# A change to a kernel

A Trainium2 kernel in Tile for eight cores. Each change is traced through the code before it is run; then its result is given, and at the end why.

## The inputs

From the reference program:

~~~python
kernel_name = 'mk_hybrid_d1_jaxref_r4_30c344'
~~~

The reference program's inputs, by name, type and shape, before any split over the cores:

~~~text
L0_attn_a_x: bfloat16 [16, 1024, 256]
L0_attn_a_log_Lam_real: bfloat16 [64]
L0_attn_a_Lam_imag: bfloat16 [64]
L0_attn_a_B_real: bfloat16 [64, 256]
L0_attn_a_B_imag: bfloat16 [64, 256]
L0_attn_a_C_real: bfloat16 [256, 64]
L0_attn_a_C_imag: bfloat16 [256, 64]
L0_attn_a_D: bfloat16 [256]
L0_attn_a_log_dt: bfloat16 [1]
L0_attn_a_W_out: bfloat16 [256, 256]
L0_attn_a_b_out: bfloat16 [256]
L0_attn_b_Wqkv: bfloat16 [256, 768]
L0_attn_b_bqkv: bfloat16 [768]
L0_attn_b_Wproj: bfloat16 [256, 256]
L0_attn_b_bproj: bfloat16 [256]
L0_ffn_cn_w1: bfloat16 [256, 256]
L0_ffn_cn_b1: bfloat16 [256]
L0_ffn_cn_w2: bfloat16 [256, 128]
L0_ffn_cn_b2: bfloat16 [128]
L0_ffn_cn_w3: bfloat16 [128, 64]
L0_ffn_cn_b3: bfloat16 [64]
L0_ffn_cn_w4: bfloat16 [64, 1]
L0_ffn_cn_b4: bfloat16 [1]
L0_ffn_gc_w1: bfloat16 [256, 128]
L0_ffn_gc_b1: bfloat16 [128]
L0_ffn_gc_w2: bfloat16 [128, 64]
L0_ffn_gc_b2: bfloat16 [64]
L0_ffn_gc_w3: bfloat16 [64, 1]
L0_ffn_gc_b3: bfloat16 [1]
L0_ffn_adaptive_range: bfloat16 [1]
~~~

## The kernel

This version passes the check below.

~~~python
import math
from contextlib import ExitStack, nullcontext
import concourse.bass as bass
import concourse.tile as tile
from concourse import mybir
BF = mybir.dt.bfloat16
F32 = mybir.dt.float32
I32 = mybir.dt.int32
ALU = mybir.AluOpType
ACT = mybir.ActivationFunctionType
EPS = 1e-5
NB = 2
NBLK = 8
T = 1024
C = 256
def input_shard_spec():
    return {"L0_attn_a_x": (("core_a", "core_b", "hbm"), None, None)}
BANKS = [
    [(0, 0, 512, 0)],
    [(0, 512, 512, 0)],
    [(1, 128, 512, 0)],
    [(1, 640, 384, 0), (7, 896, 128, 384)],
    [(2, 256, 512, 0)],
    [(2, 768, 256, 0), (6, 768, 256, 256)],
    [(3, 384, 512, 0)],
    [(3, 896, 128, 0), (5, 640, 384, 128)],
    [(4, 512, 512, 0)],
]
DIAG = {0: 0, 2: 0, 4: 0, 6: 0, 8: 0, 3: 384, 5: 256, 7: 128}
def _locate(kb, qb):
    q = qb * 128
    for bank, segs in enumerate(BANKS):
        for k, q0, n, off in segs:
            if k == kb and q0 <= q < q0 + n:
                return bank, off + q - q0
    raise AssertionError
def kernel(tc: tile.TileContext, ins: dict, outs: list) -> None:
    nc = tc.nc
    out = outs[0]
    A = {k[len("L0_"):]: v[:] for k, v in ins.items()}
    es = ExitStack()
    with es:
        P1 = es.enter_context(tc.sbuf_pool(name="persist", bufs=1))
        W1 = es.enter_context(tc.sbuf_pool(name="work", bufs=1))
        W2 = es.enter_context(tc.sbuf_pool(name="ptiles", bufs=2))
        PS = es.enter_context(tc.psum_pool(name="ps", bufs=1))
        count = [0]
        class Env:
            def __init__(self, bigs, smalls, accs=()):
                self.bigs, self.smalls, self.accs = bigs, smalls, accs
                self.nb = self.ns = 0
            def tile(self, shape, dt, bank):
                count[0] += 1
                nm = f"acc{count[0]}"
                return PS.tile(shape, dt, name=nm, tag=nm, offset=bank * 2048)
            def bank(self):
                self.nb += 1
                return self.tile([128, 512], F32, self.bigs[self.nb % len(self.bigs)])
            def pair(self):
                self.nb += 1
                return self.tile([128, 1024], F32, self.bigs[self.nb % len(self.bigs)])
            def acc(self):
                return self.tile([128, 1024], F32, self.accs[0])
            def small(self, dt=F32):
                self.ns += 1
                return self.tile([128, 512 if dt == F32 else 1024], dt, self.smalls[self.ns % len(self.smalls)])
        EP = Env([0], [4, 5, 6, 7])
        def wt(shape, dt, name, b):
            return W1.tile(shape, dt, name=f"{name}_{b}", tag=f"{name}_{b}")
        def pt(shape, dt, name):
            return P1.tile(shape, dt, name=name, tag=name)
        dma = nc.sync.dma_start
        dmg = nc.gpsimd.dma_start
        V = nc.vector
        G = nc.gpsimd
        S = nc.scalar
        MM = nc.tensor.matmul
        xb = pt([128, NB, NBLK, C], BF, "xb")
        x_in = A["attn_a_x"].rearrange("b (n p) d -> b p n d", p=128)
        col = lambda ap: ap.unsqueeze(1)
        lam = pt([128, 4], BF, "lam")
        setup = W2.tile([128, 9, 2, 512], BF, name="setup", tag="ptile")[:].rearrange("p a b c -> p (a b c)")
        wqkv = setup[:, 0:1536].rearrange("p (c s j d) -> p c s j d", c=2, s=3, j=16)
        wo = setup[:, 1536:2048].rearrange("p (c n) -> p c n", c=2)
        cri, ca, cb = (setup[:, 2048 + i * 256:2304 + i * 256].rearrange("p (c n) -> p c n", c=2) for i in range(3))
        woT = setup[:, 2816:3328].rearrange("p (c n) -> p c n", c=2)
        bri = setup[:, 3328:3584]
        S.dma_start(out=xb[:, 0, 0:4, :], in_=x_in[0][:, 0:4, :])
        for h in range(2):
            dma(out=lam[h * 64:h * 64 + 64, 1:2], in_=col(A["attn_a_Lam_imag"]))
        dma(out=lam[:, 2:3], in_=A["attn_a_log_dt"].partition_broadcast(128))
        S.dma_start(out=xb[:, 0, 4:8, :], in_=x_in[0][:, 4:8, :])
        for h in range(2):
            dma(out=lam[h * 64:h * 64 + 64, 0:1], in_=col(A["attn_a_log_Lam_real"]))
        dma(out=bri[0:64, :], in_=A["attn_a_B_real"][:, :])
        dma(out=bri[64:128, :], in_=A["attn_a_B_imag"][:, :])
        dma(out=wo, in_=A["attn_a_W_out"].rearrange("(c p) h -> p c h", p=128))
        dma(out=cri[:, :, 0:64], in_=A["attn_a_C_real"].rearrange("(c p) n -> p c n", p=128))
        dma(out=cri[:, :, 64:128], in_=A["attn_a_C_imag"].rearrange("(c p) n -> p c n", p=128))
        dvec = pt([128, 2], BF, "dvec")
        dma(out=dvec[:], in_=A["attn_a_D"].rearrange("(c p) -> p c", p=128))
        bmat = pt([128, 1, C], BF, "bmat")
        V.memset(bmat[:], 0.0)
        dma(out=bmat[0:1, 0, :], in_=A["attn_a_b_out"].unsqueeze(0))
        dma(out=xb[:, 1], in_=x_in[1])
        ident = pt([128, 128], BF, "ident")
        V.memset(ident[:], 1.0)
        ang = W2.tile([128, 4, T], F32, name="ang", tag="ptile")
        iot, u, v, hs = (ang[:, i] for i in range(4))
        G.iota(iot, pattern=[[1, T]], base=0, channel_multiplier=0,
               allow_small_or_imprecise_dtypes=True)
        G.affine_select(out=ident[:], in_=ident[:], pattern=[[1, 128]], compare_op=ALU.is_equal,
                        fill=0.0, base=0, channel_multiplier=-1)
        w1 = pt([128, 2, C], BF, "w1")
        dma(out=w1[:], in_=A["ffn_cn_w1"].rearrange("(c p) n -> p c n", p=128))
        w2 = pt([128, 2, 128], BF, "w2")
        dma(out=w2[:], in_=A["ffn_cn_w2"].rearrange("(c p) n -> p c n", p=128))
        w3 = pt([128, 64], BF, "w3")
        dma(out=w3[:], in_=A["ffn_cn_w3"][:, :])
        w4c = pt([128, 2], BF, "w4c")
        bias = pt([128, 12], BF, "bias")
        dma(out=bias[:, 0:2], in_=A["ffn_cn_b1"].rearrange("(c p) -> p c", p=128))
        dma(out=bias[:, 2:3], in_=col(A["ffn_cn_b2"]))
        for h in range(2):
            dma(out=bias[h * 64:h * 64 + 64, 3:4], in_=col(A["ffn_cn_b3"]))
            dma(out=w4c[h * 64:h * 64 + 64, 0:1], in_=A["ffn_cn_w4"][:, :])
        dma(out=bias[:, 4:5], in_=A["ffn_cn_b4"].partition_broadcast(128))
        g1 = pt([128, 2, 128], BF, "g1")
        dma(out=g1[:], in_=A["ffn_gc_w1"].rearrange("(c p) n -> p c n", p=128))
        g2 = pt([128, 64], BF, "g2")
        dma(out=g2[:], in_=A["ffn_gc_w2"][:, :])
        dma(out=bias[:, 5:6], in_=col(A["ffn_gc_b1"]))
        dma(out=bias[0:64, 6:7], in_=col(A["ffn_gc_b2"]))
        dma(out=w4c[0:64, 1:2], in_=A["ffn_gc_w3"][:, :])
        dma(out=bias[:, 7:8], in_=A["ffn_gc_b3"].partition_broadcast(128))
        dma(out=bias[:, 8:9], in_=A["ffn_adaptive_range"].partition_broadcast(128))
        dma(out=wqkv.rearrange("p c s j d -> p c (s j d)"),
            in_=A["attn_b_Wqkv"].rearrange("(c p) n -> p c n", p=128))
        wpj = pt([128, 4, C], BF, "wpj")
        V.memset(wpj[:], 0.0)
        for g in range(4):
            dma(out=wpj[32 * g:32 * g + 16], in_=A["attn_b_Wproj"].rearrange("(h g e) n -> g e h n", h=4, g=4)[g])
        dma(out=wpj[16:17, 0, :], in_=A["attn_b_bproj"].unsqueeze(0))
        bq32 = pt([32, 2, 16], BF, "bq32")
        V.memset(bq32[:], 0.0)
        bview = A["attn_b_bqkv"].rearrange("(s j d) -> s d j", s=3, d=16)
        dma(out=bq32[0:16, 0, :], in_=bview[0])
        dma(out=bq32[16:32, 0, :], in_=bview[2])
        dma(out=bq32[0:16, 1, :], in_=bview[1])
        sgn = pt([128, 2], F32, "sgn")
        V.memset(sgn[0:64, 0:1], 1.0)
        V.memset(sgn[64:128, 0:1], -1.0)
        V.tensor_scalar(sgn[:, 1:2], sgn[:, 0:1], -1.0, None, op0=ALU.mult)
        ones = pt([128, 128], BF, "ones")
        V.memset(ones[:], 1.0)
        omean = pt([128, 1], BF, "omean")
        V.memset(omean[:], 1.0 / 1024.0)
        negh = pt([128, NBLK], F32, "negh")
        V.memset(negh[:], -0.5)
        def ln_stats(src, st, hf):
            for i in range(4):
                V.bn_stats(st[:, i, :], src[:, hf * 4 + i, :])
        st0 = [wt([128, 4, 6], F32, f"bst{h}", 0) for h in range(2)]
        ln_stats(xb[:, 0], st0[0], 0)
        lf = pt([128, 16], F32, "lf")
        V.tensor_copy(lf[:, 1:3], lam[:, 1:3])
        dt_ = lf[:, 3:4]
        S.activation(dt_, lf[:, 2:3], ACT.Exp)
        V.tensor_tensor(lf[:, 7:8], lf[:, 1:2], dt_, op=ALU.mult)
        MAGIC = 12582912.0
        I2P = 1.0 / (2 * math.pi)
        C1, C2 = 6.28125, 2 * math.pi - 6.28125
        C2a = float(round(C2 * 2 ** 19) / 2 ** 19)
        C3 = C2 - C2a
        V.tensor_scalar(lf[:, 8:9], lf[:, 7:8], I2P, MAGIC, op0=ALU.mult, op1=ALU.add)
        V.tensor_scalar(lf[:, 8:9], lf[:, 8:9], -MAGIC, None, op0=ALU.add)
        V.scalar_tensor_tensor(lf[:, 9:10], lf[:, 8:9], -C1, lf[:, 7:8], op0=ALU.mult, op1=ALU.add)
        V.scalar_tensor_tensor(lf[:, 9:10], lf[:, 8:9], -C2a, lf[:, 9:10], op0=ALU.mult, op1=ALU.add)
        V.scalar_tensor_tensor(lf[:, 9:10], lf[:, 8:9], -C3, lf[:, 9:10], op0=ALU.mult, op1=ALU.add)
        V.tensor_scalar(lf[:, 10:11], lf[:, 9:10], I2P, None, op0=ALU.mult)
        V.tensor_copy(lf[:, 0:1], lam[:, 0:1])
        S.activation(lf[:, 4:5], lf[:, 0:1], ACT.Exp)
        V.tensor_tensor(lf[:, 5:6], lf[:, 4:5], dt_, op=ALU.mult)
        S.activation(lf[:, 6:7], lf[:, 5:6], ACT.Exp, scale=-1.0)
        sinT = pt([128, T], BF, "sinT")
        cosT = pt([128, T], BF, "cosT")
        V.tensor_scalar(u, iot, lf[:, 10:11], None, op0=ALU.mult)
        V.tensor_scalar(v, u, MAGIC, -MAGIC, op0=ALU.add, op1=ALU.add)
        V.tensor_tensor(u, u, v, op=ALU.subtract)
        S.activation(hs, u, ACT.Sin, scale=3.1415925)
        S.activation(sinT[:], u, ACT.Sin, scale=6.2831845)
        S.activation(v, hs, ACT.Square)
        ln_stats(xb[:, 0], st0[1], 1)
        bT = pt([128, 2, 128], BF, "bT")
        bTs = pt([128, 2, 128], BF, "bTs")
        ndt = lf[:, 11:12]
        V.tensor_scalar(ndt, dt_, -1.0, None, op0=ALU.mult)
        for c in range(2):
            ps = EP.small(BF)
            nc.tensor.transpose(ps[:, 0:128], bri[:, c * 128:(c + 1) * 128], ident[:])
            V.tensor_scalar(bT[:, c, :], ps[:, 0:128], dt_, None, op0=ALU.mult)
            V.tensor_scalar(bTs[:, c, 0:64], ps[:, 64:128], dt_, None, op0=ALU.mult)
            V.tensor_scalar(bTs[:, c, 64:128], ps[:, 0:64], ndt, None, op0=ALU.mult)
        V.tensor_scalar(cosT[:], v, -2.0, 1.0, op0=ALU.mult, op1=ALU.add)
        magT = lf[:, 6:7].to_broadcast([128, T])
        woD = pt([128, 2, C], BF, "woD")
        wAB = pt([128, 2, C], BF, "wAB")
        dv32 = pt([128, 2], F32, "dv32")
        def ssm_out_params(env):
            G.tensor_copy(dv32[:], dvec[:])
            G.tensor_copy(ca[:, :, 0:64], cri[:, :, 0:64])
            G.tensor_scalar(ca[:, :, 64:128], cri[:, :, 64:128], -1.0, None, op0=ALU.mult)
            G.tensor_scalar(cb[:, :, 0:64], cri[:, :, 64:128], -1.0, None, op0=ALU.mult)
            G.tensor_scalar(cb[:, :, 64:128], cri[:, :, 0:64], -1.0, None, op0=ALU.mult)
            for hc in range(2):
                ps = EP.small(BF)
                for oc in range(2):
                    nc.tensor.transpose(ps[:, oc * 128:(oc + 1) * 128], wo[:, oc, hc * 128:(hc + 1) * 128], ident[:])
                S.copy(woT[:, hc, :], ps[:, 0:256])
                S.activation(woD[:, hc, :], ps[:, 0:256], ACT.Copy, scale=dv32[:, hc:hc + 1])
            for i, cc in enumerate((ca, cb)):
                ps = EP.small()
                for hc in range(2):
                    MM(ps[:, 0:256], cc[:, hc, :], woT[:, hc, :], start=hc == 0, stop=hc == 1)
                S.copy(wAB[:, i, :], ps[:, 0:256])
        w4r = pt([128, 2, 128], BF, "w4r")
        g3r = pt([64, 128], BF, "g3r")
        w4f = pt([128, 2], F32, "w4f")
        bf = pt([128, 12], F32, "bf")
        cB = bf[:, 9:10]
        spos = pt([128, 128], BF, "spos")
        sneg = pt([128, 128], BF, "sneg")
        qvw = pt([128, 2, 16, 32], BF, "qvw")
        kw = pt([128, 2, 16, 32], BF, "kw")
        bqk = pt([128, 2, 16], F32, "bqk")
        rep = pt([32, 128], BF, "rep")
        def ffn_params():
            G.tensor_scalar(w1[64:128, 1, :], w1[64:128, 1, :], -1.0, None, op0=ALU.mult)
            G.tensor_copy(w4f[:, 0:1], w4c[:, 0:1])
            G.tensor_copy(w4f[0:64, 1:2], w4c[0:64, 1:2])
            G.tensor_copy(bf[:, 0:6], bias[:, 0:6])
            G.tensor_copy(bf[0:64, 6:7], bias[0:64, 6:7])
            G.tensor_copy(bf[:, 7:9], bias[:, 7:9])
            G.tensor_scalar(bf[:, 4:5], bf[:, 4:5], 0.5, None, op0=ALU.mult)
            G.tensor_scalar(bf[:, 7:8], bf[:, 7:8], 0.5, None, op0=ALU.mult)
            G.tensor_scalar(cB, bf[:, 8:9], 0.3, None, op0=ALU.mult)
            G.memset(w4r[:], 0.0)
            for h in range(2):
                r = slice(h * 64, h * 64 + 64)
                V.tensor_scalar(w4r[r, h, :], ones[r, :], w4f[r, 0:1], None, op0=ALU.mult)
            V.tensor_scalar(g3r[:], ones[0:64, :], w4f[0:64, 1:2], None, op0=ALU.mult)
            V.tensor_scalar(spos[:], ident[:], sgn[:, 0:1], None, op0=ALU.mult)
            V.tensor_scalar(sneg[:], ident[:], sgn[:, 1:2], None, op0=ALU.mult)
        def att_params():
            G.memset(kw[:], 0.0)
            for c in range(2):
                G.tensor_copy(qvw[:, c, :, 0:16], wqkv[:, c, 0])
                G.tensor_copy(qvw[:, c, :, 16:32], wqkv[:, c, 2])
                G.tensor_copy(kw[:, c, :, 0:16], wqkv[:, c, 1])
            for g in range(4):
                G.tensor_copy(rep[:, 32 * g:32 * g + 32], ident[0:32, 0:32])
            psb = EP.small()
            MM(psb[:, 0:32], rep[:], bq32[:].rearrange("p s j -> p (s j)"), start=True, stop=True)
            V.tensor_copy(bqk[:].rearrange("p s j -> p (s j)"), psb[:, 0:32])
            for b in range(NB):
                G.memset(vaug[b][:, :, :, :, 16:32], 1.0)
        def layernorm(src, xn, b, hf, eng="VG", st=None):
            n = 4
            if st is None:
                st = wt([128, n, 6], F32, f"bst{hf}", b)
                for i in range(n):
                    V.bn_stats(st[:, i, :], src[:, hf * n + i, :])
            t = wt([128, 8, n], F32, f"lnt{hf}", b)
            me, mo = st[:, :, 1], st[:, :, 4]
            V.tensor_tensor(t[:, 0], me, mo, op=ALU.subtract)
            V.tensor_tensor(t[:, 1], me, mo, op=ALU.add)
            V.tensor_tensor(t[:, 2], st[:, :, 2], st[:, :, 5], op=ALU.add)
            V.tensor_tensor(t[:, 3], t[:, 0], t[:, 0], op=ALU.mult)
            V.scalar_tensor_tensor(t[:, 4], t[:, 3], 64.0, t[:, 2], op0=ALU.mult, op1=ALU.add)
            V.tensor_scalar(t[:, 4], t[:, 4], 1.0 / 256.0, EPS, op0=ALU.mult, op1=ALU.add)
            G.tensor_tensor(t[:, 5], t[:, 4], negh[:, 0:n], op=ALU.pow)
            V.scalar_tensor_tensor(t[:, 6], t[:, 1], -0.5, t[:, 5], op0=ALU.mult, op1=ALU.mult)
            for i in range(n):
                e = eng[i % len(eng)]
                o, x = xn[:, hf * n + i, :], src[:, hf * n + i, :]
                if e == "S":
                    S.activation(o, x, ACT.Identity, scale=t[:, 5, i:i + 1], bias=t[:, 6, i:i + 1])
                else:
                    (V if e == "V" else G).tensor_scalar(o, x, t[:, 5, i:i + 1], t[:, 6, i:i + 1],
                                                         op0=ALU.mult, op1=ALU.add)
        def transposed(env, xn, dst, hf, sign=None, act=False):
            ps = env.small(BF)
            for c in range(2):
                for i in range(4):
                    nc.tensor.transpose(ps[:, c * 512 + i * 128:c * 512 + i * 128 + 128],
                                        xn[:, hf * 4 + i, c * 128:(c + 1) * 128], ident[:])
            d = dst[:, :, hf * 512:hf * 512 + 512]
            if sign is not None:
                V.tensor_copy(d[:, 0], ps[:, 0:512])
                V.tensor_scalar(d[:, 1], ps[:, 512:1024], sign, None, op0=ALU.mult)
            elif act:
                S.copy(d, ps[:].rearrange("p (c t) -> p c t", c=2))
            else:
                V.tensor_copy(d, ps[:].rearrange("p (c t) -> p c t", c=2))
        xr = pt([128, NB, NBLK, C], F32, "xr")
        x3 = pt([128, NB, NBLK, C], F32, "x3")
        def blocks(ap, blk, n=2):
            return ap[:, blk:blk + n, :].rearrange("p n d -> p (n d)")
        def ssm(env, b):
            xn = wt([128, NBLK, C], BF, "xn", b)
            xT = wt([128, 2, T], BF, "xT", b)
            v1 = wt([128, T], BF, "h10", b)
            v2 = wt([128, T], BF, "h11", b)
            z = wt([128, T], BF, "oq", b)
            for hf in range(2):
                layernorm(xb[:, b], xn, b, hf, eng="V" if b == 0 else "SG", st=st0[hf] if b == 0 else None)
                transposed(env, xn, xT, hf, act=b == 1)
            for hf in range(2):
                sl = slice(hf * 512, hf * 512 + 512)
                for w, tb, dst in ((bTs, sinT, v2), (bT, cosT, v1)):
                    ps = env.bank()
                    for c in range(2):
                        MM(ps[:], w[:, c, :], xT[:, c, sl], start=c == 0, stop=c == 1)
                    V.tensor_tensor(dst[:, sl], ps[:], tb[:, sl], op=ALU.mult)
            if b == 0:
                ssm_out_params(env)
            for hf in range(2):
                sl = slice(hf * 512, hf * 512 + 512)
                V.tensor_tensor(v1[:, sl], v1[:, sl], v2[:, sl], op=ALU.add)
                V.tensor_tensor_scan(z[:, sl], magT[:, sl], v1[:, sl], 0.0 if hf == 0 else z[:, 511:512],
                                     op0=ALU.mult, op1=ALU.add)
                V.tensor_tensor(v1[:, sl], z[:, sl], cosT[:, sl], op=ALU.mult)
                V.tensor_tensor(v2[:, sl], z[:, sl], sinT[:, sl], op=ALU.mult)
                for blk in range(hf * 4, hf * 4 + 4, 2):
                    ps = env.bank()
                    for i in range(2):
                        o = ps[:, i * 256:(i + 1) * 256]
                        sb = slice((blk + i) * 128, (blk + i) * 128 + 128)
                        MM(o, ones[:], bmat[:, 0, :], start=True, stop=False)
                        MM(o, ident[:], xb[:, b, blk + i, :], start=False, stop=False)
                        MM(o, xT[:, 0, sb], woD[:, 0, :], start=False, stop=False)
                        MM(o, xT[:, 1, sb], woD[:, 1, :], start=False, stop=False)
                        MM(o, v1[:, sb], wAB[:, 0, :], start=False, stop=False)
                        MM(o, v2[:, sb], wAB[:, 1, :], start=False, stop=True)
                    S.copy(blocks(xr[:, b], blk), ps[:])
        last = {}
        def after(key):
            return tc.issue_after(last[key].ins) if key in last else nullcontext()
        class Ffn:
            def __init__(self, env, b, res, dst, name, wait=None):
                self.env, self.b, self.res, self.dst, self.name, self.wait = env, b, res, dst, name, wait
                self.xn = wt([128, NBLK, C], BF, "xn", b)
                self.oq = wt([128, 2, T], BF, "oq", b)
                self.cA = None
            def norm(self, hf):
                layernorm(self.res, self.xn, self.b, hf)
                transposed(self.env, self.xn, self.oq, hf, sign=sgn[:, 0:1])
            def act(self, *args, **kw):
                with after(self.wait):
                    last[self.name] = S.activation(*args, **kw)
            def tiny(self, lhs, rhs, rows, func, bias, dst, scale=1.0):
                ps = self.env.bank()
                for n, (l, r) in enumerate(zip(lhs, rhs)):
                    MM(ps[0:rows, 0:1], l, r, start=n == 0, stop=n == len(lhs) - 1)
                self.act(dst, ps[0:rows, 0:1], func, bias=bias, scale=scale)
            def glob(self):
                b = self.b
                ps = self.env.bank()
                for c in range(2):
                    for i in range(NBLK):
                        MM(ps[:, c:c + 1], self.xn[:, i, c * 128:(c + 1) * 128], omean[:],
                           start=i == 0, stop=i == NBLK - 1)
                gm = wt([128, 2], BF, "gm", b)
                V.tensor_copy(gm[:], ps[:, 0:2])
                ga = wt([128, 1], BF, "ga", b)
                self.tiny([g1[:, c, :] for c in range(2)], [gm[:, c:c + 1] for c in range(2)], 128,
                          ACT.Gelu, bf[:, 5:6], ga[:])
                yield 0.5
                gb = wt([64, 1], BF, "gb", b)
                self.tiny([g2[:]], [ga[:]], 64, ACT.Gelu, bf[0:64, 6:7], gb[:])
                yield 0.5
                gt = wt([128, 4], F32, "gt", b)
                self.tiny([g3r[:]], [gb[:]], 128, ACT.Tanh, bf[:, 7:8], gt[:, 0:1], scale=0.5)
                V.tensor_tensor(gt[:, 1:2], gt[:, 0:1], bf[:, 8:9], op=ALU.mult)
                V.tensor_scalar(gt[:, 2:3], gt[:, 1:2], 0.7, 0.1, op0=ALU.mult, op1=ALU.add)
                self.cA = gt[:, 2:3]
                yield 0.5
            def half(self, hf):
                b, env, oq = self.b, self.env, self.oq
                sl = slice(hf * 512, hf * 512 + 512)
                o_, q_ = oq[:, 0, sl], oq[:, 1, sl]
                for k in range(3):
                    h1 = wt([128, 2, 512], BF, f"h1{hf}", b)
                    for m in range(2):
                        ps = env.bank()
                        for c in range(2):
                            MM(ps[:], w1[:, c, m * 128:(m + 1) * 128], oq[:, c, sl], start=c == 0, stop=c == 1)
                        self.act(h1[:, m, :], ps[:], ACT.Gelu, bias=bf[:, m:m + 1])
                        yield 0.8
                    ps = env.bank()
                    for c in range(2):
                        MM(ps[:], w2[:, c, :], h1[:, c, :], start=c == 0, stop=c == 1)
                    h2 = wt([128, 512], BF, f"h2{hf}", b)
                    self.act(h2[:], ps[:], ACT.Gelu, bias=bf[:, 2:3])
                    yield 1.4
                    ps = env.bank()
                    for i in range(2):
                        MM(ps[i * 64:i * 64 + 64, 0:256], w3[:], h2[:, i * 256:i * 256 + 256], start=True, stop=True)
                    h3 = wt([128, 256], BF, f"h3{hf}", b)
                    self.act(h3[:], ps[:, 0:256], ACT.Gelu, bias=bf[:, 3:4])
                    yield 1.0
                    ps = env.bank()
                    for i in range(2):
                        MM(ps[:, i * 256:i * 256 + 256], w4r[:, i, :], h3[:], start=True, stop=True)
                    th = wt([128, 512], BF, f"th{hf}", b)
                    self.act(th[:], ps[:], ACT.Tanh, bias=bf[:, 4:5], scale=0.5)
                    yield 1.2
                    t1 = wt([128, 512], BF, f"t1{hf}", b)
                    t2 = wt([128, 512], BF, f"t2{hf}", b)
                    assert self.cA is not None
                    V.tensor_scalar(th[:], th[:], cB, self.cA, op0=ALU.mult, op1=ALU.add)
                    V.tensor_tensor(t1[:], th[:], q_, op=ALU.mult)
                    V.tensor_tensor(t2[:], th[:], o_, op=ALU.mult)
                    if k < 2:
                        V.tensor_tensor(o_, o_, t1[:], op=ALU.add)
                        V.tensor_tensor(q_, q_, t2[:], op=ALU.subtract)
                    else:
                        for j in range(2):
                            ps = env.bank()
                            for i in range(2):
                                lo = (j * 2 + i) * 128
                                sb = slice(lo, lo + 128)
                                o = ps[:, i * 256:i * 256 + 128]
                                MM(o, o_[:, sb], ident[:], start=True, stop=False)
                                MM(o, t1[:, sb], ident[:], start=False, stop=True)
                                o = ps[:, i * 256 + 128:i * 256 + 256]
                                MM(o, q_[:, sb], spos[:], start=True, stop=False)
                                MM(o, t2[:, sb], sneg[:], start=False, stop=True)
                            blk = hf * 4 + j * 2
                            V.tensor_tensor(blocks(self.dst, blk), ps[:], blocks(self.res, blk), op=ALU.add)
                    yield 1.8
        kq = P1.tile([128, 2, NB, 4, T], BF, name="kq", tag="kq")
        kT = [kq[:, 0, b] for b in range(NB)]
        qvT = [kq[:, 1, b] for b in range(NB)]
        vaug = [pt([128, 4, NBLK, 4, 32], BF, f"vaug{b}") for b in range(NB)]
        dsum = P1.tile([128, 512], F32, name="dsum", tag="sinT")
        dmin = P1.tile([128, 512], BF, name="dmin", tag="cosT")
        def guard_init():
            G.memset(dsum[:], 0.0)
            G.memset(dmin[:], 1.0)
        def qkv(env, b):
            xn = wt([128, NBLK, C], BF, "xn", b)
            xT = wt([128, 2, T], BF, "xT", b)
            for hf in range(2):
                layernorm(xr[:, b], xn, b, hf)
                yield 7
                transposed(env, xn, xT, hf)
                yield 1
            xg = xT[:].rearrange("p c (h g t) -> p c h g t", h=4, g=4)
            for s, (w, dst) in enumerate(((qvw, qvT[b]), (kw, kT[b]))):
                dv = dst.rearrange("p h (t j) -> p j h t", j=16)
                for jj in range(8):
                    ps = env.bank()
                    for j in range(2):
                        for c in range(2):
                            for g in range(4):
                                MM(ps[32 * g:32 * g + 32, j * 256:(j + 1) * 256], w[:, c, jj * 2 + j, :],
                                   xg[:, c, :, g, :], start=c == 0, stop=c == 1,
                                   tile_position=(0, 32 * g))
                        if j == 0:
                            yield 1
                    js = slice(jj * 2, jj * 2 + 2)
                    V.tensor_tensor(dv[:, js], ps[:].rearrange("p (j h t) -> p j h t", j=2, h=4),
                                    bqk[:, s, js].unsqueeze(2).unsqueeze(3).to_broadcast([128, 2, 4, 64]),
                                    op=ALU.add)
                    yield 2
                if s == 0:
                    for hg in range(4):
                        ps = env.small(BF)
                        for kb in range(NBLK):
                            nc.tensor.transpose(ps[:, kb * 128:(kb + 1) * 128],
                                                qvT[b][:, hg, kb * 128:(kb + 1) * 128], ident[:])
                        V.tensor_copy(vaug[b][:, hg, :, :, 0:16],
                                      ps[:].rearrange("p (k g r) -> p k g r", k=NBLK, g=4)[:, :, :, 16:32])
                        yield 2
        def att_scores(env, b, pair, bank, ptile):
            hg, gp = divmod(pair, 2)
            ps = env.pair()
            for n, (kb, q0, cnt, off) in enumerate(BANKS[bank]):
                for i in range(2):
                    g = gp * 2 + i
                    MM(ps[:, i * 512 + off:i * 512 + off + cnt],
                       kT[b][32 * g:32 * g + 16, hg, kb * 128:(kb + 1) * 128],
                       qvT[b][32 * g:32 * g + 16, hg, q0:q0 + cnt],
                       start=True, stop=True, tile_position=(32 * g, 0))
            pv = ptile[:, bank].rearrange("p i n -> p (i n)")
            with after("ffn1_1" if b == 0 else "att_0"):
                exp = S.activation(pv, ps[:], ACT.Exp, scale=0.25)
            if pair == 7 and bank == 8:
                last[f"att_{b}"] = exp
            if bank in DIAG:
                d = DIAG[bank]
                G.affine_select(out=ptile[:, bank, :, d:d + 128], in_=ptile[:, bank, :, d:d + 128],
                                pattern=[[0, 2], [1, 128]], compare_op=ALU.is_ge, fill=0.0,
                                base=0, channel_multiplier=-1)
        def pv_steps(env, b, pair, ptile, yT):
            hg, gp = divmod(pair, 2)
            ps = env.acc()
            pieces = []
            for bank, segs in enumerate(BANKS):
                for kb, q0, cnt, off in segs:
                    cut = min(max(512 - q0, 0), cnt)
                    pieces += [(bank, kb, q, n, o) for q, n, o in ((q0, cut, off), (q0 + cut, cnt - cut, off + cut)) if n]
            final = {q // 512: k for k, (_, _, q, _, _) in enumerate(pieces)}
            for k, (bank, kb, q, n, o) in enumerate(pieces):
                for i in range(2):
                    rhs = ptile[:, bank, i, o:o + n]
                    for lhs, pos in ((vaug[b][:, hg, kb, gp * 2 + i, :], 2 * gp + i), (ones[:, 0:32], 2 * (1 - gp) + i)):
                        MM(ps[32 * pos:32 * pos + 32, q:q + n], lhs, rhs, start=kb == 0,
                           stop=k == final[q // 512], tile_position=(0, 32 * pos))
                yield
            yp = slice(64 * gp, 64 * gp + 64)
            sp = slice(64 - 64 * gp, 128 - 64 * gp)
            for hf in range(2):
                sl = slice(hf * 512, hf * 512 + 512)
                rb = W2.tile([128, 512], F32, name="rb", tag="rb")
                V.reciprocal(rb[yp, :], ps[sp, sl])
                V.tensor_tensor(yT[yp, hg, sl], ps[yp, sl], rb[yp, :], op=ALU.mult)
                G.tensor_tensor(dsum[yp, :], dsum[yp, :], rb[yp, :], op=ALU.add)
                V.tensor_tensor(dmin[yp, :], dmin[yp, :], rb[yp, :], op=ALU.min)
            yield
        def attention(env, b, yT, side):
            prev = None
            wait = 2
            with tc.manual_schedule(engines={mybir.EngineType.PE}):
                for pair in range(8):
                    ptile = W2.tile([128, 9, 2, 512], BF, name="ptile", tag="ptile")
                    for bank in range(9):
                        att_scores(env, b, pair, bank, ptile)
                        if prev is not None and bank >= 2:
                            for _ in range(3):
                                next(prev, None)
                        wait -= 1
                        if wait <= 0:
                            wait = next(side, 1000)
                    prev = pv_steps(env, b, pair, ptile, yT)
                for _ in side:
                    pass
                for _ in prev:
                    pass
        def proj(env, b, yT):
            for blk in range(0, NBLK, 2):
                ps = env.bank()
                for i in range(2):
                    o = ps[:, i * 256:(i + 1) * 256]
                    sl = slice((blk + i) * 128, (blk + i) * 128 + 128)
                    for hg in range(4):
                        MM(o, yT[:, hg, sl], wpj[:, hg, :], start=hg == 0, stop=hg == 3)
                V.tensor_tensor(blocks(x3[:, b], blk), ps[:], blocks(xr[:, b], blk), op=ALU.add)
                yield 2
        def gather(b, mine):
            every = last.get("every")
            if every is None:
                every = last["every"] = P1.tile([128, 8, NBLK, C], BF, name="every", tag="kq")
            with tc.collective(replica_groups=[list(range(8))], shared_outs=[every[:]], sems=1) as cc:
                (recv,) = cc.sems
                cc.remote_dma_broadcast_einops(every[:].rearrange("p r n d -> p r (n d)"), mine[:].rearrange("p n d -> p (n d)"),
                                               remote_sem=recv, repeat="R p f -> S p R f")
                cc.wait_inc(recv, 16, acquire=[every[:]])
            for r in range(8):
                eng = nc.sync if r % 2 else nc.scalar
                eng.dma_start(out=out[2 * r + b].rearrange("(n p) d -> p n d", p=128), in_=every[:, r])
        def weave(*gens):
            live = [[t, g] for t, g in gens]
            while live:
                e = min(live, key=lambda e: e[0])
                try:
                    e[0] += next(e[1])
                except StopIteration:
                    live.remove(e)
        def run(gen):
            for _ in gen:
                pass
        EF = [Env([0, 1, 2], [6]), Env([3, 4, 5], [7])]
        EA = Env([0, 2], [], [4])
        EB = Env([6, 7], [6, 7])
        ssm(EF[0], 0)
        ffn_params()
        f = Ffn(EF[0], 0, xr[:, 0], xr[:, 0], "ffn1_0")
        f.norm(0)
        f.norm(1)
        weave((3.0, f.glob()), (0.0, f.half(0)), (2.5, f.half(1)))
        ssm(EF[1], 1)
        att_params()
        f = Ffn(EF[1], 1, xr[:, 1], xr[:, 1], "ffn1_1")
        f.norm(0)
        f.norm(1)
        weave((3.0, f.glob()), (0.0, f.half(0)), (2.5, f.half(1)))
        run(qkv(EF[0], 0))
        yT = [P1.tile([128, 4, T], BF, name="yT0", tag="xb"), wt([128, 4, T], BF, "yT", 1)]
        guard_init()
        attention(EA, 0, yT[0], qkv(EB, 1))
        mine = [wt([128, NBLK, C], BF, "xT", b) for b in range(NB)]
        f0 = Ffn(EF[0], 0, x3[:, 0], mine[0], "ffn2_0", "att_1")
        def tail0():
            yield from proj(EB, 0, yT[0])
            f0.env = EB
            for hf in range(2):
                layernorm(f0.res, f0.xn, 0, hf)
                yield 7
                transposed(EB, f0.xn, f0.oq, hf, sign=sgn[:, 0:1])
                yield 2
            f0.env = EF[0]
        attention(EA, 1, yT[1], tail0())
        run(proj(EF[1], 1, yT[1]))
        f1 = Ffn(EF[1], 1, x3[:, 1], mine[1], "ffn2_1", "att_1")
        f1.norm(0)
        f1.norm(1)
        weave((3.0, f0.glob()), (0.0, f0.half(0)), (2.5, f0.half(1)),
              (11.0, f1.glob()), (8.0, f1.half(0)), (10.5, f1.half(1)))
        for b in range(NB):
            gather(b, mine[b])
~~~

## The check

Each version is built for the chip and then run in the instruction-level simulator with its race detector on. The run must end, and the outputs must be finite and agree with the reference within bounds. A version can fail by a data race, a semaphore race, a deadlock, NaN or inf, wrong values, a read of memory that it has not written, or a refusal by the build. The simulator fills memory that was never written with NaN and refuses most reads of bytes that still belong to an earlier tile. Tile gives a tile its slot at its first write; tiles of one tag take their slots in the order in which the code first writes them, while other ready work may be reordered; a deadlock over slots is found when the kernel is built.

## Change 1, to the kernel above

~~~diff
--- before.py
+++ after.py
@@ -99,7 +99,7 @@
         dma(out=cri[:, :, 64:128], in_=A["attn_a_C_imag"].rearrange("(c p) n -> p c n", p=128))
         dvec = pt([128, 2], BF, "dvec")
         dma(out=dvec[:], in_=A["attn_a_D"].rearrange("(c p) -> p c", p=128))
-        bmat = pt([128, 1, C], BF, "bmat")
+        bmat = pt([128, 2, C], BF, "bmat")
         V.memset(bmat[:], 0.0)
         dma(out=bmat[0:1, 0, :], in_=A["attn_a_b_out"].unsqueeze(0))
         dma(out=xb[:, 1], in_=x_in[1])
@@ -136,11 +136,9 @@
         dma(out=bias[:, 8:9], in_=A["ffn_adaptive_range"].partition_broadcast(128))
         dma(out=wqkv.rearrange("p c s j d -> p c (s j d)"),
             in_=A["attn_b_Wqkv"].rearrange("(c p) n -> p c n", p=128))
-        wpj = pt([128, 4, C], BF, "wpj")
-        V.memset(wpj[:], 0.0)
-        for g in range(4):
-            dma(out=wpj[32 * g:32 * g + 16], in_=A["attn_b_Wproj"].rearrange("(h g e) n -> g e h n", h=4, g=4)[g])
-        dma(out=wpj[16:17, 0, :], in_=A["attn_b_bproj"].unsqueeze(0))
+        wpj = pt([128, 2, C], BF, "wpj")
+        dma(out=wpj[:], in_=A["attn_b_Wproj"].rearrange("(c p) n -> p c n", p=128))
+        dma(out=bmat[0:1, 1, :], in_=A["attn_b_bproj"].unsqueeze(0))
         bq32 = pt([32, 2, 16], BF, "bq32")
         V.memset(bq32[:], 0.0)
         bview = A["attn_b_bqkv"].rearrange("(s j d) -> s d j", s=3, d=16)
@@ -443,11 +441,7 @@
         kT = [kq[:, 0, b] for b in range(NB)]
         qvT = [kq[:, 1, b] for b in range(NB)]
         vaug = [pt([128, 4, NBLK, 4, 32], BF, f"vaug{b}") for b in range(NB)]
-        dsum = P1.tile([128, 512], F32, name="dsum", tag="sinT")
-        dmin = P1.tile([128, 512], BF, name="dmin", tag="cosT")
-        def guard_init():
-            G.memset(dsum[:], 0.0)
-            G.memset(dmin[:], 1.0)
+        rr = pt([128, NB, 4, NBLK, 4], F32, "rr")
         def qkv(env, b):
             xn = wt([128, NBLK, C], BF, "xn", b)
             xT = wt([128, 2, T], BF, "xT", b)
@@ -503,61 +497,74 @@
                 G.affine_select(out=ptile[:, bank, :, d:d + 128], in_=ptile[:, bank, :, d:d + 128],
                                 pattern=[[0, 2], [1, 128]], compare_op=ALU.is_ge, fill=0.0,
                                 base=0, channel_multiplier=-1)
+        pieces = []
+        for bank_, segs in enumerate(BANKS):
+            for kb, q0, cnt, off in segs:
+                cut = min(max(512 - q0, 0), cnt)
+                pieces += [(bank_, kb, q, n, o) for q, n, o in ((q0, cut, off), (q0 + cut, cnt - cut, off + cut)) if n]
+        final = {q // 512: k for k, (_, _, q, _, _) in enumerate(pieces)}
         def pv_steps(env, b, pair, ptile, yT):
             hg, gp = divmod(pair, 2)
             ps = env.acc()
-            pieces = []
-            for bank, segs in enumerate(BANKS):
-                for kb, q0, cnt, off in segs:
-                    cut = min(max(512 - q0, 0), cnt)
-                    pieces += [(bank, kb, q, n, o) for q, n, o in ((q0, cut, off), (q0 + cut, cnt - cut, off + cut)) if n]
-            final = {q // 512: k for k, (_, _, q, _, _) in enumerate(pieces)}
             for k, (bank, kb, q, n, o) in enumerate(pieces):
                 for i in range(2):
-                    rhs = ptile[:, bank, i, o:o + n]
-                    for lhs, pos in ((vaug[b][:, hg, kb, gp * 2 + i, :], 2 * gp + i), (ones[:, 0:32], 2 * (1 - gp) + i)):
-                        MM(ps[32 * pos:32 * pos + 32, q:q + n], lhs, rhs, start=kb == 0,
-                           stop=k == final[q // 512], tile_position=(0, 32 * pos))
+                    g = 2 * gp + i
+                    MM(ps[32 * g:32 * g + 32, q:q + n], vaug[b][:, hg, kb, g, :], ptile[:, bank, i, o:o + n],
+                       start=kb == 0, stop=k == final[q // 512], tile_position=(0, 32 * g))
                 yield
             yp = slice(64 * gp, 64 * gp + 64)
-            sp = slice(64 - 64 * gp, 128 - 64 * gp)
-            for hf in range(2):
-                sl = slice(hf * 512, hf * 512 + 512)
-                rb = W2.tile([128, 512], F32, name="rb", tag="rb")
-                V.reciprocal(rb[yp, :], ps[sp, sl])
-                V.tensor_tensor(yT[yp, hg, sl], ps[yp, sl], rb[yp, :], op=ALU.mult)
-                G.tensor_tensor(dsum[yp, :], dsum[yp, :], rb[yp, :], op=ALU.add)
-                V.tensor_tensor(dmin[yp, :], dmin[yp, :], rb[yp, :], op=ALU.min)
+            V.tensor_copy(yT[yp, :], ps[yp, :])
             yield
-        def attention(env, b, yT, side):
+        def normalise(env, b, hg, yT, ysb):
+            ps = env.small(BF)
+            for qb in range(NBLK):
+                nc.tensor.transpose(ps[:, qb * 128:(qb + 1) * 128], yT[:, qb * 128:(qb + 1) * 128], ident[:])
+            pv = ps[:].rearrange("p (q g e) -> p q g e", q=NBLK, g=4)
+            rv = rr[:, b, hg]
+            V.reciprocal(rv, pv[:, :, :, 16])
+            V.tensor_tensor(ysb[:, :, hg * 64:hg * 64 + 64].rearrange("p q (g d) -> p q g d", g=4), pv[:, :, :, 0:16],
+                            rv.unsqueeze(3).to_broadcast([128, NBLK, 4, 16]), op=ALU.mult)
+        def attention(env, b, ysb, side, senv):
             prev = None
             wait = 2
+            yTs = {}
             with tc.manual_schedule(engines={mybir.EngineType.PE}):
                 for pair in range(8):
+                    hg, gp = divmod(pair, 2)
                     ptile = W2.tile([128, 9, 2, 512], BF, name="ptile", tag="ptile")
+                    if gp == 0:
+                        yTs[hg] = W2.tile([128, T], BF, name="yT", tag="yT")
                     for bank in range(9):
                         att_scores(env, b, pair, bank, ptile)
                         if prev is not None and bank >= 2:
                             for _ in range(3):
                                 next(prev, None)
+                        if gp == 1 and bank == 3 and hg > 0:
+                            normalise(senv, b, hg - 1, yTs[hg - 1], ysb)
                         wait -= 1
                         if wait <= 0:
                             wait = next(side, 1000)
-                    prev = pv_steps(env, b, pair, ptile, yT)
+                    prev = pv_steps(env, b, pair, ptile, yTs[hg])
                 for _ in side:
                     pass
                 for _ in prev:
                     pass
-        def proj(env, b, yT):
+                normalise(senv, b, 3, yTs[3], ysb)
+        def proj(env, b, ysb):
+            yT = wt([128, 2, T], BF, "xT", b)
+            for hf in range(2):
+                transposed(env, ysb, yT, hf)
+                yield 2
             for blk in range(0, NBLK, 2):
                 ps = env.bank()
                 for i in range(2):
                     o = ps[:, i * 256:(i + 1) * 256]
                     sl = slice((blk + i) * 128, (blk + i) * 128 + 128)
-                    for hg in range(4):
-                        MM(o, yT[:, hg, sl], wpj[:, hg, :], start=hg == 0, stop=hg == 3)
+                    MM(o, ones[:], bmat[:, 1, :], start=True, stop=False)
+                    MM(o, yT[:, 0, sl], wpj[:, 0, :], start=False, stop=False)
+                    MM(o, yT[:, 1, sl], wpj[:, 1, :], start=False, stop=True)
                 V.tensor_tensor(blocks(x3[:, b], blk), ps[:], blocks(xr[:, b], blk), op=ALU.add)
-                yield 2
+                yield 3
         def gather(b, mine):
             every = last.get("every")
             if every is None:
@@ -583,7 +590,8 @@
                 pass
         EF = [Env([0, 1, 2], [6]), Env([3, 4, 5], [7])]
         EA = Env([0, 2], [], [4])
-        EB = Env([6, 7], [6, 7])
+        EB = Env([6], [6])
+        EN = Env([], [7])
         ssm(EF[0], 0)
         ffn_params()
         f = Ffn(EF[0], 0, xr[:, 0], xr[:, 0], "ffn1_0")
@@ -597,13 +605,12 @@
         f.norm(1)
         weave((3.0, f.glob()), (0.0, f.half(0)), (2.5, f.half(1)))
         run(qkv(EF[0], 0))
-        yT = [P1.tile([128, 4, T], BF, name="yT0", tag="xb"), wt([128, 4, T], BF, "yT", 1)]
-        guard_init()
-        attention(EA, 0, yT[0], qkv(EB, 1))
+        ysb = [wt([128, NBLK, C], BF, "ysb", b) for b in range(NB)]
+        attention(EA, 0, ysb[0], qkv(EB, 1), EN)
         mine = [wt([128, NBLK, C], BF, "xT", b) for b in range(NB)]
         f0 = Ffn(EF[0], 0, x3[:, 0], mine[0], "ffn2_0", "att_1")
         def tail0():
-            yield from proj(EB, 0, yT[0])
+            yield from proj(EB, 0, ysb[0])
             f0.env = EB
             for hf in range(2):
                 layernorm(f0.res, f0.xn, 0, hf)
@@ -611,8 +618,8 @@
                 transposed(EB, f0.xn, f0.oq, hf, sign=sgn[:, 0:1])
                 yield 2
             f0.env = EF[0]
-        attention(EA, 1, yT[1], tail0())
-        run(proj(EF[1], 1, yT[1]))
+        attention(EA, 1, ysb[1], tail0(), EN)
+        run(proj(EF[1], 1, ysb[1]))
         f1 = Ffn(EF[1], 1, x3[:, 1], mine[1], "ffn2_1", "att_1")
         f1.norm(0)
         f1.norm(1)
~~~

### Trace

1. The diff, hunk by hunk.
 - `bmat` grows to [128,2,C]; row 0 of slot 1 receives `attn_b_bproj`.
 - `wpj` shrinks to [128,2,C] with one DMA; its memset and the bias row are gone.
 - `dsum`, `dmin` and `guard_init` (tags sinT, cosT) go; `rr` [128,2,4,8,4] F32 arrives.
 - `pieces` and `final` move out of `pv_steps`. The ones-matmuls and the `rb` work are replaced by one copy into `yT[yp, :]`.
 - `normalise` is new: it transposes in bank 7 and writes `ysb`.
 - `attention` takes `senv` and makes a W2 tile, tag "yT", per hg. `proj` transposes `ysb` into a tile of tag xT_b.
 - `EB` becomes bank 6 only, `EN` bank 7. `yT0` (tag xb) and `yT_1` are replaced by `ysb_b`.

2. Weights and bias. The old layout took Wproj row h*64+g*16+e. The new one loads `"(c p) n -> p c n"`, so wpj[p,c] is row c*128+p. `ysb` column hg*64+g*16+d, transposed by c blocks of 128, lands at the same row index, so contraction matches. The memset of all `bmat` precedes both DMAs into row 0, and Tile orders these overlapping writes. `ones` times `bmat[:,1,:]` sums 127 zeros and the bias, once per output. The slot-0 use in `ssm` keeps its index.

3. Can the new PV accumulate wrongly? `pieces` has 1+1+2+2+2+2+2+2+1 = 15 entries. Piece 0 (kb 0, q 0, n 512) starts bank 4, piece 1 (kb 0, q 512) bank 5; a middle one, kb 2 at q 256, n 256, adds in bank 4. For gp=0 the quadrants are 0 and 1, for gp=1 they are 2 and 3. Each starting matmul covers the full 512 columns of its quadrant, so every later piece adds onto set bits, matching the Trainium skill's PSUM page on zero regions. The last for q//512=0 is kb 3 at q 384, n 128; for 1 it is kb 4. Only `ps[yp, :]` is read, exactly the partitions written. The half that is no longer written is not read.

4. Does `vaug` supply the sum? `vaug[..., 0:16]` comes from the V transposes, and `G.memset(vaug[b][:, :, :, :, 16:32], 1.0)` fills the remaining sixteen columns. Row 32g+16 of `yT` is therefore the softmax denominator. All 32 rows of each quadrant are written, so the full 128-row transpose meets no unwritten row once both pairs are copied.

5. Is `yTs[hg-1]` complete when `normalise` is emitted? The pv generator of pair p advances in pair p+1, banks 2..8, three steps each: 21 calls. It needs 15 yields, then the copy and one yield: 16. The copy of pair 1 is emitted during pair 2; `normalise` for hg 0 comes at pair 3, bank 3. Middle: yTs[1] completes in pair 4, normalised in pair 5. Last: pair 7 is drained by `for _ in prev`, then `normalise(senv, b, 3, ...)` follows. Each read comes after its write.

6. Slots of tag "yT", two of them. hg 2 is first written by pair 4's copy, emitted in pair 5 at about the sixteenth step (bank 7). It needs the slot of hg 0, read last at pair 3. hg 3 is first written in pair 7 and needs hg 1, read at pair 5, bank 3. In the second attention, hg 0 follows the first attention's hg 2. No later PE instruction is needed to free an earlier slot, so the manual PE order forms no cycle.

7. Does proj's yT clash with `mine` on tag xT_b? `mine` is requested earlier, but its first write is in `half` at k=2, after `tail0` and after `proj(EF[1],1,...)`. Slots are given at first write. For b=0 the order is qkv's xT, proj's yT, mine[0]; for b=1 likewise, qkv(EB,1) being drained in attention 0. All have 4096 bytes. This order closes the question.

8. PSUM banks. Scores use 0-1 and 2-3, the accumulator 4-5, the side 6, normalise 7. Within the side generator a bank-6 tile is finished before the next is first written; the yield at `j == 0` holds a tile open, but only bank 7 or other banks are touched meanwhile. BF [128,1024] is 2048 bytes, one bank. The acc tiles of consecutive pairs overlap by offset, so the next first matmul waits for the copy out.

9. Operand legality. The transposes are bf16 in and out with even unit-step rows. `V.reciprocal(rv, pv[:, :, :, 16])` reads bf16 PSUM at byte 32 with a stride, allowed for reads by the PSUM page, into fp32 SBUF. The multiply has one PSUM input and one SBUF broadcast; output [128,8,4,16] has three free dims, like the qkv bias add. Four hg values cover columns 0..255 of `ysb` before `transposed` reads them. All partition starts agree (64gp on both sides). Moving the loops to kernel scope overwrites no name used later.

10. Space. Changes: bmat +512, wpj -1024, rr +1024, W2 yT +4096, rb -4096, ysb +8192, yT_1 -8192: net +512. With each tile rounded to 32 bytes, persist is 109408 (xr and x3 32768, kq 32768, vaug 16384, xb 8192, the rest 19296); work is 2*30272 = 60544; ptile 36864 and yT 4096. The sum is 210912 against about 212,800, leaving about 1,900 bytes. It fits, although the margin is thin.

11. Numerics. The denominator and the unnormalised output are now each rounded to bf16 before division, a relative error of a few thousandths; old yT was bf16 too. The denominator is positive, since every causal row has its diagonal, so no division by zero arises. The effect is small beside the residual.

12. Weighing: nothing found fails. The riskiest access is the full-row transpose of `yTs[hg-1]`, closed by its emission at `gp == 1 and bank == 3`, one pair after the second copy. The thin space margin and the added rounding remain small risks. The forecast is a pass.

Verdict before the run: it passes the check (chance of passing: 85 in 100).

### Result

The version passed the check.

## Why change 1 passed

A near version deadlocked:

~~~text
concourse.bass_interp.DeadlockException: Deadlock detected!
Tile every_4142 (needed by I-4144, InstRemoteDMABroadcastHostgenTriggerAnt from kernel.py::572) is waiting for a slot of tag 'kq' of pool 'persist' (bufs=1); all of that tag's slots are held by kq_236.
Tile acc171_1981 (needed by I-1982, InstMatmult from kernel.py::521) is waiting for a slot of tag 'acc171' (without tag= or offset=, a tile's tag is its name) of pool 'ps' (bufs=1); live tiles on the bytes of that tag's free slots: acc169_1959.
If the tiles on a line above must be live at the same time, raise bufs= for their tag or give some of them another tag.
[cut]
~~~

From that version to this one:

~~~diff
--- before.py
+++ after.py
@@ -591,5 +591,6 @@
         EF = [Env([0, 1, 2], [6]), Env([3, 4, 5], [7])]
         EA = Env([0, 2], [], [4])
-        EB = Env([6, 7], [6, 7])
+        EB = Env([6], [6])
+        EN = Env([], [7])
         ssm(EF[0], 0)
         ffn_params()
@@ -606,5 +607,5 @@
         run(qkv(EF[0], 0))
         ysb = [wt([128, NBLK, C], BF, "ysb", b) for b in range(NB)]
-        attention(EA, 0, ysb[0], qkv(EB, 1), EB)
+        attention(EA, 0, ysb[0], qkv(EB, 1), EN)
         mine = [wt([128, NBLK, C], BF, "xT", b) for b in range(NB)]
         f0 = Ffn(EF[0], 0, x3[:, 0], mine[0], "ffn2_0", "att_1")
@@ -618,5 +619,5 @@
                 yield 2
             f0.env = EF[0]
-        attention(EA, 1, ysb[1], tail0(), EB)
+        attention(EA, 1, ysb[1], tail0(), EN)
         run(proj(EF[1], 1, ysb[1]))
         f1 = Ffn(EF[1], 1, x3[:, 1], mine[1], "ffn2_1", "att_1")
~~~

The place closest to breaking is the choice of PSUM banks for `normalise` and the side generator. In `qkv`, a tile from `env.bank()` gets its j=0 matmuls, then `if j == 0: yield 1` suspends it. Its j=1 matmuls, and the add that empties it, are emitted later. With `manual_schedule` on PE, whatever `attention` emits in between runs first.

The near version gave `normalise` the same `EB = Env([6, 7], [6, 7])`. `nb` and `ns` advance separately, so `env.small(BF)` can pick the bank of the open tile. The message says acc171 waits on bytes where acc169 is live. The numbering fits: acc169 opened by the side at the end of bank 2, acc170 the score tile of bank 3, acc171 the transposes of `normalise`. By the diff's hunk headers, `kernel.py::521` is the `nc.tensor.transpose` line of `normalise`, and counting every `Env.tile` call from the first `EP.small` gives these three numbers. Both draw bank 7: acc169 is the fifth `bank()` call of `EB` (`nb` 5), acc171 its third `small()` call (`ns` 3). Those transposes wait for acc169's release, which needs PE instructions queued behind them. The `every` wait on `kq_236` follows: its users never finish.

Here `EB = Env([6], [6])` and `EN = Env([], [7])` keep the two apart, and scores and accumulator hold banks 0 to 5. The deciding rule comes from the code and message: a fixed PE order must not put a tile's first write before the instructions that free its bytes.

On a chip. No chip run of this version is shown, and a pass in the simulator leaves that open.

The trace in hindsight. Step 8 decided it: it noted that "the yield at `j == 0` holds a tile open" and that other work meets only other banks. Recounted and confirmed: 15 pieces, 21 calls against 16 needed, net 512 bytes, 210912 in total with about 1,900 left. Step 12 ranked the transpose of `yTs[hg-1]` as riskiest, while the near run broke at the bank sharing of step 8. Step 11's "small beside the residual" was an estimate; the pass shows only that the outputs stay within the bounds for this check's inputs, and that the thin space margin suffices.

To carry over. When work is inserted between the yields of a generator under a manual PE order, check whether a PSUM tile stays open across a yield and whether the inserted work can draw the same bank, counting the environment's rotation counters.
